# A change to a kernel

A Trainium2 kernel in Tile. Each change is traced through the code before it is run; then its result is given, and at the end why.

## The inputs

From the reference program:

~~~python
kernel_name = 'mk_conv_attn_hybrid_d2_conv_nchw128_f0d9c6'
~~~

The reference program's inputs, by name, type and shape:

~~~text
x: float32 [4, 128, 64, 64]
L0_conv_Wq: float32 [64, 128]
L0_conv_sq: float32 [64]
L0_conv_bq: float32 [64]
L0_conv_Wk: float32 [64, 128]
L0_conv_sk: float32 [64]
L0_conv_bk: float32 [64]
L0_conv_Wvg: float32 [256, 128]
L0_conv_svg: float32 [256]
L0_conv_bvg: float32 [256]
L0_conv_Wp: float32 [128, 128]
L0_conv_sp: float32 [128]
L0_conv_bp: float32 [128]
L1_attn_W: float32 [128, 128]
L1_attn_b: float32 [128]
L1_ffn_W: float32 [128, 128]
L1_ffn_V: float32 [128, 128]
L1_ffn_gamma: float32 [128]
L1_ffn_beta: float32 [128]
~~~

## The kernel

This version passes the check below. Parts that the changes do not touch are left out, as marked.

~~~python
from collections import deque
from contextlib import ExitStack
from functools import partial
import concourse.bass as bass
import concourse.tile as tile
from concourse import mybir
from concourse.masks import make_identity
from concourse._compat import with_exitstack
F32 = mybir.dt.float32
I32 = mybir.dt.int32
AF = mybir.ActivationFunctionType
ALU = mybir.AluOpType
AX = mybir.AxisListType
PSUM = bass.MemoryType.PSUM
DRAM = bass.MemoryType.DRAM
P = 128
B, C, N = 4, 128, 4096
DQ = 64
SCALE = DQ ** -0.5
GROUP = 4
NT = N // P
EPS_GN, EPS_LN, EPS_BN = 1e-5, 1e-5, 1e-5
QB = 512
NB = N // QB
NQ = QB // P
PAIRS = NT // 2
LAG = 2
SHIFT = 48.0
L, W = 32, 10
G = N // L
GB = QB // L
DEN_LO, DEN_HI = 2.0**-60, 2.0**100
TOL = 2.0**-18
SQ, BQ, SK, BK, SG, BG, GAMMA, BETA = range(8)
# ... lines 35 to 43 left out
):
# ... lines 45 to 47 left out
    const = ctx.enter_context(tc.tile_pool(name="const", bufs=1))
    dram = ctx.enter_context(tc.tile_pool(name="dram", bufs=1, space=DRAM))
    wxs_d = dram.tile([B, P, L // 2, G, 2], F32, name="wxs_d")
    t_d = dram.tile([B, NB, P, 4, NQ, 32], F32, name="t_d")
    turn_d = [dram.tile([P, QB], F32, name=f"turn{i}_d") for i in range(8)]
    t2_d = dram.tile([B, C, N], F32, name="t2_d")
    wx_d = dram.tile([B, C, N], F32, name="wx_d")
    w = const.tile([P, 8 * P], F32, name="w")
    w_q, w_k, w_v, w_g, w_p, w_a, w_f, v_t = (w[:, bass.ts(i, P)] for i in range(8))
    par = const.tile([P, 8], F32, name="par")
    bpc = const.tile([P, 1], F32, name="bpc")
    bc = const.tile([P, 4, P], F32, name="bc")
    def load():
        nc.sync.dma_start(w, wts)
        nc.sync.dma_start(par, cols)
        for i in (0, 1):
            nc.sync.dma_start(bc[:, i, :], rows[i, :].partition_broadcast(P))
        nc.sync.dma_start(bpc, rows[3:4, :].rearrange("a p -> p a"))
        for i in (2, 3):
            nc.sync.dma_start(bc[:, i, :], rows[i, :].partition_broadcast(P))
    def col(i):
        return par[:, i : i + 1]
    ident = const.tile([P, P], F32, name="ident")
    make_identity(nc, ident)
    gavg = const.tile([P, P], F32, name="gavg")
# ... lines 73 to 82 left out
    quart = const.tile([P, P], F32, name="quart")
# ... lines 84 to 94 left out
    own = const.tile([P, 4], F32, name="own")
    nc.vector.tensor_reduce(own, ident.rearrange("p (a i) -> p a i", a=4), AX.X, ALU.add)
    mhalf = const.tile([P, NQ], F32, name="mhalf")
    nc.gpsimd.memset(mhalf, -0.5)
    ones = const.tile([P, 1], F32, name="ones")
    nc.gpsimd.memset(ones, 1.0)
    shift = const.tile([P, 1], F32, name="shift")
    nc.gpsimd.memset(shift, -SHIFT)
    w_vs, w_ps = w_v, w_p
    par2 = const.tile([P, 2], F32, name="par2")
    def scales():
        nc.vector.tensor_mul(w_v, w_v, bc[:, 0, :])
        nc.vector.tensor_mul(w_p, w_p, bc[:, 2, :])
        nc.vector.tensor_scalar(par2, par[:, SG : BG + 1], 0.5, None, ALU.mult)
    def shifts():
        nc.vector.tensor_scalar(bpc, bpc, -1.0, None, ALU.add)
    def inv_sqrt(dst, var, eps):
        n = dst.shape[1]
        nc.gpsimd.tensor_scalar(dst, var, eps, None, ALU.add)
        nc.gpsimd.tensor_tensor(dst, dst, mhalf[:, :n], ALU.pow)
    par_ok = const.tile([P, 4], F32, name="par_ok")
    fast(
# ... lines 117 to 121 left out
    with ExitStack() as st:
        ps = st.enter_context(tc.tile_pool(name="ps_f", bufs=1, space=PSUM))
        bad = const.tile([1, 1], I32, name="bad")
        n_ok = ps.tile([1, 1], F32, tag="f", name="n_ok")
        nc.tensor.matmul(n_ok, lhsT=par_ok[:, 0:1], rhs=ones, start=True, stop=True)
        nc.vector.tensor_scalar(bad, n_ok, P - 0.5, None, ALU.is_lt)
    again = nc.values_load(bad[0:1, 0:1], min_val=0, max_val=1, skip_runtime_bounds_check_because="a comparison gives 0 or 1")
    with tc.If(again > 0):
        general(
# ... lines 131 to 134 left out
class Work:
    def __init__(self):
        self.now = 0
        self.chains = []
    def __len__(self):
        return len(self.chains)
    def add(self, tasks, behind=1, alone=False, first=False):
        before = [c for c in self.chains if not c["alone"]]
        chain = dict(
            tasks=deque(tasks), ready=self.now + tasks[0][0], count=0, behind=behind, alone=alone,
            before=before[-1] if before and not alone and not first else None,
        )
        self.chains.insert(0 if first else len(self.chains), chain)
    def may(self, c):
        b = c["before"]
        if c["ready"] > self.now:
            return False
        if b is None or not b["tasks"]:
            return True
        return c["behind"] is not None and b["count"] > c["count"] + c["behind"]
    def step(self, c):
        task = c["tasks"].popleft()[1]
        c["count"] += 1
        if c["tasks"]:
            c["ready"] = self.now + c["tasks"][0][0]
        else:
            self.chains.remove(c)
        task()
    def run(self):
        for c in self.chains:
            if self.may(c):
                self.step(c)
                return True
        return False
    def force(self):
        self.step(self.chains[0])
# ... lines 171 to 173 left out
):
    nc = tc.nc
    keep_ctx = ExitStack()
    keep = keep_ctx.enter_context(tc.tile_pool(name="keep", bufs=1))
    bn_st = keep.tile([P, B * NB, 6], F32, name="bn_st")
    den_all = keep.tile([P, 2 * B * NT], F32, name="den_all")
    mv = keep.tile([P, 2], F32, name="bn_mv")
    gain = keep.tile([P, 1], F32, name="gain")
    bias = keep.tile([P, 1], F32, name="bias")
    first_y = keep.tile([P, 1], F32, name="first_y")
    half = keep.tile([P, 1], F32, name="half")
    nc.gpsimd.memset(half, 0.5)
    first_bias = keep.tile([P, 1], F32, name="first_bias")
    with ExitStack() as st:
        big = st.enter_context(tc.tile_pool(name="big", bufs=1))
        ep = st.enter_context(tc.tile_pool(name="ep", bufs=4))
        accp = st.enter_context(tc.tile_pool(name="accp", bufs=1))
        work = st.enter_context(tc.tile_pool(name="work", bufs=1))
        stat = st.enter_context(tc.tile_pool(name="stat", bufs=4))
        ps_o = keep_ctx.enter_context(tc.tile_pool(name="ps_o", bufs=3, space=PSUM))
        ps_m = keep_ctx.enter_context(tc.tile_pool(name="ps_m", bufs=1, space=PSUM))
        scores_ctx = ExitStack()
        ps_s = scores_ctx.enter_context(tc.tile_pool(name="ps_s", bufs=2, space=PSUM))
        ahead: deque = deque()
        pending = Work()
        def nothing():
            if ahead:
                ahead.popleft()()
        done = set()
        def flush(until=None):
            while pending and until not in done:
                pending.force()
        def attention(score_mm, bias, scale, weigh, finish, need):
            fifo: deque = deque()
            o = None
            def pop():
                nonlocal o
                n, p, e, acc = fifo.popleft()
                if p == 0:
                    o = None
                o = weigh(o, n, p, e)
                if p == PAIRS - 1:
                    finish(n, o, acc)
            for n in range(NB):
                acc = first = None
                for p in range(PAIRS):
                    need(n, p)
                    ps = ps_s.tile([P, 2, QB], F32, tag="s", name="ps")
# ... lines 222 to 224 left out
                    e = ep.tile([P, 2, QB], F32, tag="e", name="e")
                    nc.scalar.activation(e, ps, AF.Exp, scale=scale)
                    if p == 0:
                        first = e
                    elif p == 1:
                        acc = accp.tile([P, 2, QB], F32, tag="acc", name="acc", bufs=2)
                        nc.vector.tensor_tensor(acc, first, e, ALU.add)
                    else:
                        nc.vector.tensor_tensor(acc, acc, e, ALU.add)
                    fifo.append((n, p, e, acc))
                    if len(fifo) > LAG:
                        pop()
                        if p == 0:
                            pop()
                    if ahead:
                        ahead.popleft()()
                    else:
                        pending.run()
                    pending.now += 1
            while fifo:
                pop()
        def halves(lhsT, rhs):
            cols = rhs.shape[-1]
            m = ps_s.tile([P, 2, QB], F32, tag="s", name="m2")
            for r in range(2):
                rs = bass.ts(r, DQ)
                nc.tensor.matmul(m[:, r, :cols], lhsT=lhsT[rs], rhs=rhs[rs], start=True, stop=True)
            return m[:, 0, :cols], m[:, 1, :cols]
        def turn_out(blocks, dst):
            d = work.tile([P, 4, NQ, 32], F32, tag="d", name="d", bufs=2)
            turned = nc.vector.transpose(d.rearrange("q a j i -> q j a i"), blocks)
            if n_moves == 1:
                tc.keep_in_program_order(turned)
            for f in range(4):
                nc.sync.dma_start(
                    dst.rearrange("(a i) m -> i a m", a=4)[:, :, bass.ts(f, P)],
                    d[bass.ts(f, 32)].rearrange("i a j k -> i a (j k)"),
                )
        def move(blocks, dst):
            nonlocal n_moves
            via = turn_d[n_moves % len(turn_d)]
            n_moves += 1
            turn_out(blocks, via)
            nc.sync.dma_start(dst, via)
        n_moves = 0
        def layernorm(src, dst):
            mv = stat.tile([P, NQ, 2], F32, tag="mv", name="mv")
            rstd = stat.tile([P, NQ], F32, tag="rstd", name="rstd")
            sums: deque = deque()
            for j in range(NQ):
                s6 = stat.tile([P, 6], F32, tag="s6", name="s6")
                nc.vector.bn_stats(s6, src[j])
                sums.append((mv[:, j, :], s6))
                if j > 0:
                    nc.vector.bn_aggr(*sums.popleft())
            nc.vector.bn_aggr(*sums.popleft())
            inv_sqrt(rstd, mv[:, :, 1], EPS_LN)
            for j in range(NQ):
                nc.vector.tensor_scalar(
                    dst[j], src[j], mv[:, j, 0:1], rstd[:, j : j + 1],
                    ALU.subtract, ALU.mult,
                )
        def tiles(t):
            return [t[:, :, j, :] for j in range(NQ)]
        def flat(t):
            return t.rearrange("q p j i -> q (p j i)")
        def quarters(t):
            return [t[:, j, :].rearrange("q (p i) -> q p i", p=4) for j in range(NQ)]
        def both(first, second):
            def run():
                first()
                second()
            return run
        def prepare(b, bank):
            nxt = keep.tile([P, 4 * N], F32, tag="next", name="nxt")
# ... lines 300 to 302 left out
            mv = stat.tile([P, 2], F32, tag="gmv", name="gmv", bufs=2)
            dev = stat.tile([P, 3], F32, tag="gdev", name="gdev", bufs=2)
            s6 = stat.tile([P, 8, 6], F32, tag="gs6", name="gs6", bufs=1)
# ... lines 306 to 308 left out
            def stats(i):
                for j in range(2 * i, 2 * i + 2):
                    nc.vector.bn_stats(s6[:, j, :], xg[:, bass.ts(j, 512)])
            def mean():
                nc.vector.bn_aggr(mv, s6.rearrange("p a b -> p (a b)"))
                m = ps_m.tile([P, 1], F32, tag="m", name="gm")
                nc.tensor.matmul(m, lhsT=gavg, rhs=mv[:, 0:1], start=True, stop=True)
                nc.vector.tensor_copy(dev[:, 0:1], m)
                nc.vector.tensor_sub(dev[:, 1:2], mv[:, 0:1], dev[:, 0:1])
                nc.vector.scalar_tensor_tensor(
                    dev[:, 1:2], dev[:, 1:2], dev[:, 1:2], mv[:, 1:2], ALU.mult, ALU.add
                )
            def variance():
                m = ps_m.tile([P, 1], F32, tag="m", name="gv")
                nc.tensor.matmul(m, lhsT=gavg, rhs=dev[:, 1:2], start=True, stop=True)
                nc.vector.tensor_copy(dev[:, 2:3], m)
                inv_sqrt(dev[:, 2:3], dev[:, 2:3], EPS_GN)
            def normalise(i):
                xs = xg[:, bass.ts(i, N // 8)]
                normed = nc.vector.tensor_scalar(
                    xs, xs, dev[:, 0:1], dev[:, 2:3], ALU.subtract, ALU.mult
                )
                if b == 0 and i % 4 > 0:
                    tc.keep_in_program_order(normed)
            def product(ch, m):
                nc.tensor.matmul(m, lhsT=wt["qk"], rhs=xg[:, bass.ts(ch, 512)], start=True, stop=True)
            lo, hi = slice(0, DQ), slice(DQ, P)
            def queries_of(ch, m):
                cs = bass.ts(ch, 512)
                nc.vector.tensor_scalar(
                    q[lo, cs], m[lo, :], par[lo, SQ : SQ + 1], par[lo, BQ : BQ + 1],
                    ALU.mult, ALU.add,
                )
                nc.scalar.activation(
                    q[hi, cs], m[lo, :], AF.Identity, bias=par[lo, BQ : BQ + 1],
                    scale=par[lo, SQ : SQ + 1],
                )
            def keys_of(ch, m, at=slice(0, 512)):
                ks = k[lo if ch < 4 else hi, bass.ts(ch % 4, 512)]
                nc.vector.tensor_scalar(
                    ks[:, at], m[hi, at], par[hi, SK : SK + 1], par[hi, BK : BK + 1],
                    ALU.mult, ALU.add,
                )
            def queries_keys(ch):
                m = bank(False)
                product(ch, m)
                queries_of(ch, m)
                keys_of(ch, m)
# ... lines 357 to 389 left out
            def gate(ch):
                cs = bass.ts(ch, 512)
                m = bank(ch % 2 == 0)
                nc.tensor.matmul(m, lhsT=wt["g"], rhs=xg[:, cs], start=True, stop=True)
                nc.scalar.activation(
                    xg[:, cs], m, AF.Tanh, bias=par2[:, 1:2], scale=par2[:, 0:1]
                )
                nc.vector.tensor_scalar(xg[:, cs], xg[:, cs], 0.5, 0.5, ALU.mult, ALU.add)
# ... lines 398 to 411 left out
        def layer0(b, gate, q, k, v, need):
            h = big.tile([P, NT, C], F32, tag="h", name="h")
            qt = big.tile([P, N], F32, tag="qt", name="qt")
            def score_mm(n, p, half):
                r = bass.ts(half, DQ)
                return k[r, bass.ts(p, P)], q[r, bass.ts(n, QB)]
            def weigh(o, n, p, e):
                if o is None:
                    o = [ps_o.tile([P, QB], F32, tag="o", name=f"o{r}") for r in range(2)]
                for h in range(2):
                    for r in range(2):
                        rs = bass.ts(r, DQ)
                        nc.tensor.matmul(
                            o[r], lhsT=v[rs, p + h * PAIRS, :], rhs=e[rs, h, :],
                            start=(p == 0 and h == 0), stop=(p == PAIRS - 1 and h == 1),
                        )
                return o
            def finish(n, o, acc):
                cs, ts = bass.ts(n, QB), bass.ts(n, NQ)
                og = work.tile([P, QB], F32, tag="og", name="og")
                nc.scalar.copy(og, o[1])
                nc.vector.tensor_tensor(og, o[0], og, ALU.add)
                nc.vector.tensor_tensor(og, og, gate[:, cs], ALU.mult)
                rinv = stat.tile([P, NQ], F32, tag="rinv", name="rinv")
                xb = work.tile([P, QB], F32, tag="xb", name="xb")
                t = work.tile([P, 4, NQ, 32], F32, tag="t", name="t", bufs=2)
                yt = work.tile([P, 4, NQ, 32], F32, tag="h2", name="yt")
                nc.sync.dma_start(xb, x[b, :, cs])
                biased = nc.gpsimd.tensor_scalar(xb, xb, bpc, None, ALU.add)
                if b == 0 and n == 0:
                    tc.keep_in_program_order(biased)
                sub = stat.tile([P, 4, NQ], F32, tag="sub", name="sub", bufs=2)
                def sums():
                    half, blocks = acc[:, 0, :], acc[:, 1, :]
                    nc.vector.tensor_tensor(half, half, blocks, ALU.add)
                    nc.vector.transpose(blocks, half)
                    nc.vector.tensor_reduce(
                        sub, blocks.rearrange("q (f j k) -> q f j k", j=NQ, f=4), AX.X, ALU.add
                    )
                    move(xb.rearrange("c (f j k) -> c j f k", j=NQ, f=4), flat(t))
                def denominators():
                    m0, m1 = halves(quart, sub.rearrange("q f j -> q (f j)"))
                    tot = stat.tile([P, 4, NQ], F32, tag="tot", name="tot", bufs=2)
                    both = tot.rearrange("q f j -> q (f j)")
                    nc.vector.tensor_copy(both, m0)
                    nc.vector.tensor_tensor(both, both, m1, ALU.add)
                    nc.vector.tensor_tensor(
                        tot, tot,
                        own.rearrange("q (f j) -> q f j", j=1).to_broadcast([P, 4, NQ]), ALU.mult,
                    )
                    den = den_all[:, b * NT + n * NQ : b * NT + (n + 1) * NQ]
                    nc.vector.tensor_reduce(den, tot.rearrange("q f j -> q j f"), AX.X, ALU.add)
                    nc.vector.reciprocal(rinv, den)
                def projection():
                    m0, m1 = halves(wt["ps"], og)
                    nc.scalar.copy(og, m1)
                    nc.vector.tensor_tensor(og, m0, og, ALU.add)
                    move(og.rearrange("c (f j k) -> c j f k", j=NQ, f=4), flat(yt))
                def tokens():
                    for j in range(NQ):
                        nc.vector.scalar_tensor_tensor(
                            t[:, :, j, :], yt[:, :, j, :], rinv[:, j : j + 1], t[:, :, j, :],
                            ALU.mult, ALU.add,
                        )
                    nc.sync.dma_start(t_d[b, n], t)
                    layernorm(tiles(t), quarters(h[:, ts, :]))
                    move(h[:, ts, :].rearrange("q j (p i) -> q j p i", p=4), qt[:, cs])
                    hn = h[:, ts, :].rearrange("q j c -> q (j c)")
                    nc.gpsimd.tensor_scalar(hn, hn, 1.0, None, ALU.add)
                    done.add((b, n))
                pending.add([(0, sums), (4, denominators), (2, projection), (4, tokens)], behind=None)
            attention(score_mm, None, SCALE, weigh, finish, need)
            return h, qt
        def layer1(b, h, qt):
            oacc = big.tile([P, NB, QB], F32, tag="oacc", name="oacc")
            dd = big.tile([P, 2, NQ * QB], F32, tag="dd", name="dd")
            tt = big.tile([P, 3, NQ * QB], F32, tag="tt", name="tt")
# ... lines 489 to 496 left out
            def queries(n):
                cs = bass.ts(n, QB)
                m = ps_m.tile([P, QB], F32, tag="m", name="mq")
                moved = qt[:, cs].rearrange("c (p j k) -> c j p k", j=NQ, p=4)
                nc.tensor.matmul(m, lhsT=wt["a"], rhs=moved, start=True, stop=True)
                nc.scalar.copy(qt[:, cs], m)
# ... lines 503 to 520 left out
            def order(n):
                return [0, 1] if b == B - 1 and n == 0 else list(range(n, -1, -1))
            def turns(n, a):
                return a < n and not (b == B - 1 and n == 1)
            def upper(n, a):
                return a == n > 0
            STEPS = [[slice(0, 512), slice(512, 896)], [slice(0, 256), slice(256, 384)]]
            def columns(n, a, i, half, e):
                if upper(n, a):
                    j = 2 * i + half
                    return slice(j * P, QB), e.rearrange("p a b -> p (a b)")[:, STEPS[i][half]]
                return slice(0, QB), e[:, half, :]
            def packed(d, n, a):
                if upper(n, a):
                    return d[:, : 4 * 6 * 32].rearrange("q (f s j) -> q f s j", f=4, s=6)
                return d.rearrange("q (f b k j) -> q f b k j", f=4, b=NQ, k=NQ)
# ... lines 537 to 554 left out
            def send(n, a, d, t, queue, fs):
                size = (6 if upper(n, a) else 16) * 32
                for p in range(4):
                    for f in fs:
                        queue.dma_start(
                            t[bass.ts(f, 32), bass.ts(p, size)], d[bass.ts(p, 32), bass.ts(f, size)]
                        )
            def own_products():
                _, n, t, o = own_turned.popleft()
                assert any(f[0] == n for f in fifo)
                t = t[:, : 4 * 6 * 32].rearrange("q (p s k) -> q p s k", p=4, s=6)
                for j, s in ((3, 3), (2, 1), (1, 0)):
                    nc.tensor.matmul(
                        o[:, : j * P], lhsT=h[:, NQ * n + j, :],
                        rhs=t[:, :, s : s + j, :].rearrange("q p k j -> q k p j"),
                        start=False, stop=False,
                    )
            def direct():
                n, a, i, e, o = fifo.popleft()
                for half in range(2):
                    cols, es = columns(n, a, i, half, e)
                    nc.tensor.matmul(
                        o[:, cols], lhsT=h[:, NQ * a + 2 * i + half, :], rhs=es,
                        start=(a == order(n)[0] and i == 0 and half == 0),
                        stop=(a == order(n)[-1] and i == 1 and half == 1),
                    )
                if a == order(n)[-1] and i == 1:
                    part(n, o)
            def reversed_products():
                _, n, a, t = turned.popleft()
                ot = ps_o.tile([P, QB], F32, tag="o", name="ot")
                for j in range(NQ):
                    nc.tensor.matmul(
                        ot, lhsT=h[:, NQ * n + j, :],
                        rhs=t.rearrange("q (p b k j) -> q b k p j", p=4, b=NQ, k=NQ)[:, j],
                        start=(j == 0), stop=(j == NQ - 1),
                    )
                part(a, ot)
            def part(n, o):
                if n in begun:
                    nc.vector.tensor_tensor(oacc[:, n, :], oacc[:, n, :], o, ALU.add)
                else:
                    nc.vector.tensor_copy(oacc[:, n, :], o)
                begun.add(n)
                parts[n] += 1
                if parts[n] == NB - n - (b == B - 1 and n == 0):
                    finish(n)
            def finish_moved(n):
                cs = bass.ts(n, QB)
                rinv = stat.tile([P, NQ], F32, tag="rinv", name="rinv")
                t = ot = th = None
                def sums():
                    nonlocal t, ot
                    t = work.tile([P, 4, NQ, 32], F32, tag="t", name="t1", bufs=2)
                    nc.sync.dma_start(t, t_d[b, n])
                    ot = work.tile([P, 4, NQ, 32], F32, tag="og", name="otk")
                    move(oacc[:, n, :].rearrange("c (j f k) -> c j f k", j=NQ, f=4), flat(ot))
                def tokens():
                    nonlocal th
                    reciprocals(n, ot.rearrange("q p j i -> q j p i"), AX.XY, rinv)
                    for j in range(NQ):
                        nc.vector.scalar_tensor_tensor(
                            t[:, :, j, :], ot[:, :, j, :], rinv[:, j : j + 1], t[:, :, j, :],
                            ALU.mult, ALU.add,
                        )
                    h2 = work.tile([P, 4, NQ, 32], F32, tag="h2", name="h2m")
                    layernorm(tiles(t), tiles(h2))
                    th = work.tile([P, QB], F32, tag="th", name="thm")
                    move(h2.rearrange("q p j i -> q j p i"), th)
                    turn_out(t.rearrange("q p j i -> q j p i"), t2_d[b, :, cs])
                def inputs():
                    recurrence_inputs(n, th, ps_m.tile([P, QB], F32, tag="m", name="mw"))
                pending.add([(0, sums), (8, tokens), (8, inputs)])
            def reciprocals(n, o, axes, rinv):
                at = (B + b) * NT + n * NQ
                den = den_all[:, at : at + NQ]
                nc.vector.tensor_reduce(den, o, axes, ALU.add)
                nc.vector.tensor_scalar(den, den, 1.0 / C, None, ALU.mult)
                nc.vector.reciprocal(rinv, den)
            def recurrence_inputs(n, th, m):
                nc.tensor.matmul(m, lhsT=wt["f"], rhs=th, start=True, stop=True)
                nc.vector.bn_stats(bn_st[:, b * NB + n, :], m)
                m = m.rearrange("p (g i s) -> p i g s", i=L // 2, s=2)
                if b == B - 1 and n == 0:
                    last_inputs.append(m)
                elif b == B - 1:
                    nc.vector.tensor_copy(wxs[:, :, b, bass.ts(n, GB), :], m)
                else:
                    wx = work.tile([P, L // 2, GB, 2], F32, tag="wx", name="wx")
                    nc.vector.tensor_copy(wx, m)
                    nc.sync.dma_start(wxs_d[b, :, :, bass.ts(n, GB), :], wx)
            def finish(n):
                if b < B - 1 or n >= 4:
                    return finish_moved(n)
                cs = bass.ts(n, QB)
                rinv = stat.tile([P, NQ], F32, tag="rinv", name="rinv")
                t = work.tile([P, 4, NQ, 32], F32, tag="t", name="t1", bufs=2)
                if b == B - 1 and n == 0:
                    one, two = (ep.tile([P, 2, QB], F32, tag="e", name="last") for _ in range(2))
                    h2, t1 = (one[:, r, :].rearrange("q (j c) -> q j c", j=NQ) for r in range(2))
                    th = two[:, 0, :]
                    def bank():
                        return ps_o.tile([P, QB], F32, tag="o", name="ml")
                else:
                    h2 = work.tile([P, NQ, C], F32, tag="h2", name="h2")
                    th = work.tile([P, QB], F32, tag="th", name="th")
                    t1 = work.tile([P, NQ, C], F32, tag="og", name="t1b")
                    def bank():
                        return ps_m.tile([P, QB], F32, tag="m", name="m1")
                nc.sync.dma_start(t, t_d[b, n])
                def tokens():
                    m = bank().rearrange("q (j c) -> q j c", j=NQ)
                    for j in range(NQ):
                        nc.tensor.transpose(m[:, j, :], oacc[:, n, bass.ts(j, P)], ident)
                    if b == B - 1 and n == 0:
                        take_banks()
                    reciprocals(n, m, AX.X, rinv)
                    for j in range(NQ):
                        nc.vector.scalar_tensor_tensor(
                            t1[:, j, :].rearrange("q (p i) -> q p i", p=4),
                            m[:, j, :].rearrange("q (p i) -> q p i", p=4), rinv[:, j : j + 1],
                            t[:, :, j, :], ALU.mult, ALU.add,
                        )
                    layernorm(quarters(t1), quarters(h2))
                def result():
                    turn_out(t1.rearrange("q j (p i) -> q j p i", p=4), t2_d[b, :, cs])
                def turn():
                    m = bank()
                    for j in range(NQ):
                        nc.tensor.transpose(m[:, bass.ts(j, P)], h2[:, j, :], ident)
                    nc.scalar.copy(
                        th.rearrange("c (p j k) -> c j p k", j=NQ, p=4),
                        m.rearrange("c (j p k) -> c j p k", j=NQ, p=4),
                    )
                    result()
                def inputs():
                    recurrence_inputs(n, th, bank())
                if b == B - 1 and n == 0:
                    pending.add([(0, tokens)], first=True)
                    pending.add([(0, turn), (0, inputs)])
                elif b == B - 1 and n == 1:
                    pending.add([(0, tokens), (4, turn), (2, inputs)])
                elif b == B - 1 and n < 4:
                    pending.add([(0, tokens), (2, turn), (2, inputs)])
                else:
                    pending.add([(0, tokens), (8, turn), (2, inputs)])
            for n in [NB - 2, NB - 1] + list(range(NB - 3, -1, -1)):
                o = None
# ... lines 703 to 705 left out
                for a in order(n):
# ... lines 707 to 710 left out
                    for i in range(2):
                        ps = ps_s.tile([P, 2, QB], F32, tag="s", name="ps")
                        e = ep.tile([P, 2, QB], F32, tag="e", name="e")
                        if a == n == 0 and i == 1:
                            quarter(n, ps, e, before)
                        else:
                            width = 0
                            for half in range(2):
# ... lines 719 to 729 left out
                            )
                            if turns(n, a) or upper(n, a):
                                turn_tiles(n, a, i, e, packed(d, n, a))
                        if unsent:
                            unsent.popleft()()
                        before = e
                        if o is None:
                            o = ps_o.tile([P, QB], F32, tag="o", name="o")
                        if n == NB - 2 and i == 0 and a > 0:
                            queries(a - 1)
                        elif n == NB - 2 and a == 0 and i == 1:
                            flush((b, NB - 1))
                            queries(NB - 1)
                        fifo.append((n, a, i, e, o))
                        clock += 1
                        if own_turned and own_turned[0][0] <= clock:
                            own_products()
                        if len(fifo) > LAG:
                            direct()
                            if a == order(n)[0] and i == 0:
                                direct()
                        if turned and turned[0][0] <= clock:
                            reversed_products()
                        if not pending.run():
                            nothing()
                        pending.now += 2
                    if turns(n, a) or upper(n, a):
                        own = 3 if upper(n, a) else 2
                        send(n, a, d, t, nc.sync, range(own))
                        for f in range(own, NQ):
                            unsent.append(partial(send, n, a, d, t, nc.scalar, (f,)))
                    if upper(n, a):
                        own_turned.append((clock + 3, n, t, o))
                    elif turns(n, a):
                        turned.append((clock + 4, n, a, t))
            while unsent:
                unsent.popleft()()
# ... lines 767 to 770 left out
            for _ in turned:
                pending.add([(0, reversed_products)], alone=True)
        HB = B // 2
        banks = [[None] * 3 for _ in range(2)]
        last_inputs = []
        ordered = ExitStack()
        def mark(m, cols):
            nc.tensor.matmul(
                m[:, :cols], lhsT=ident, rhs=bc.rearrange("p a c -> p (a c)")[:, :cols],
                start=True, stop=True, skip_group_check=True,
            )
        def take_banks():
            scores_ctx.close()
            ps_r = keep_ctx.enter_context(tc.tile_pool(name="ps_r", bufs=1, space=PSUM))
            for i in (1, 2):
                for r in range(2):
                    banks[r][i] = ps_r.tile([P, QB], F32, tag=f"r{r}{i}", name="ps_r")
            banks[0][0] = ps_o.tile([P, QB], F32, tag="o", name="ps_r")
            banks[1][0] = ps_m.tile([P, QB], F32, tag="m", name="ps_r")
            for r in range(2):
                for i in range(3):
                    mark(banks[r][i], HB * G)
            busy(4)
        def busy(times):
            for _ in range(times):
                mark(banks[0][0], QB)
        def own_bank(_):
            return ps_m.tile([P, 512], F32, tag="m", name="mp")
        def first_bank(spare):
            return ps_o.tile([P, QB], F32, tag="o", name="po") if spare else own_bank(spare)
        parts0, norm, chunks, gates = prepare(0, first_bank)
        load()
        def warm(cols):
            m = ps_o.tile([P, QB], F32, tag="o", name="warm")
            nc.tensor.matmul(
                m[:, :cols], lhsT=ident, rhs=parts0[0][:, 1536 : 1536 + cols], start=True, stop=True
            )
# ... lines 808 to 823 left out
        def need(n, p):
            if n == 0:
                while p // 4 > 0 and n_ahead - len(ahead) < 4 * (p // 4):
                    ahead.popleft()()
        for b in range(B):
# ... lines 829 to 834 left out
            else:
                wxs = keep.tile([P, L // 2, B, G, 2], F32, tag="next", name="wxs")
# ... lines 837 to 859 left out
    with ExitStack() as st:
        scan = st.enter_context(tc.tile_pool(name="scan", bufs=1))
        t2 = scan.tile([P, B, N], F32, name="t2s")
        for b in range(B):
            nc.sync.dma_start(t2[:, b, :], t2_d[b])
        y = scan.tile([P, L // 2, B, G, 2], F32, name="y")
        state = scan.tile([P, B, G + 1], F32, name="state")
# ... lines 867 to 869 left out
        def bank(k, s):
            return banks[s][k % 3][:, : HB * G].rearrange("p (b g) -> p b g", g=G)
        def at(tile_, i, bs):
            return tile_[:, i // 2, bs, :, i % 2]
        def preload(k):
            if k < len(steps):
                for s, bs in enumerate(halves):
                    nc.vector.tensor_scalar(bank(k, s), at(wxs, steps[k], bs), gain, None, ALU.mult)
# ... lines 878 to 908 left out
        ok = scan.tile([P, 2, 2 * B * NT], F32, name="ok")
# ... lines 910 to 913 left out
        gap = scan.tile([P, B, G - 1], F32, name="gap")
# ... lines 915 to 920 left out
def general(tc, x, out, t2_d, wx_d, weights, col, par, bc, ident, gavg, inv_sqrt):
    nc = tc.nc
    w_q, w_k, w_vs, w_g, w_ps, w_a, w_f, v_t = weights
    QB = 256
    NQ = QB // P
    NB = N // QB
    KC = 1024
    NC = N // KC
    CS = 256
    LS = 128
    ctx = ExitStack()
    keep = ctx.enter_context(tc.tile_pool(name="gkeep", bufs=1))
    bn_st = keep.tile([P, B * NB, 6], F32, name="gbn_st")
    with ExitStack() as st:
        big = st.enter_context(tc.tile_pool(name="g_big", bufs=1))
        pp = st.enter_context(tc.tile_pool(name="g_pp", bufs=14))
        ptp = st.enter_context(tc.tile_pool(name="g_ptp", bufs=3))
        work = st.enter_context(tc.tile_pool(name="g_work", bufs=2))
        stat = st.enter_context(tc.tile_pool(name="g_stat", bufs=8))
        ps_s = st.enter_context(tc.tile_pool(name="g_ps_s", bufs=2, space=PSUM))
        ps_t = st.enter_context(tc.tile_pool(name="g_ps_t", bufs=2, space=PSUM))
        ps_o = st.enter_context(tc.tile_pool(name="g_ps_o", bufs=1, space=PSUM))
        ps_m = st.enter_context(tc.tile_pool(name="g_ps_m", bufs=1, space=PSUM))
        pending: deque = deque()
        def pop():
            if pending:
                pending.popleft()()
        def flush():
            while pending:
                pop()
        def attention(score_mm, scale, v, key_tile, finish):
            def scores(n, s):
                mx = stat.tile([P, NC], F32, tag="mx", name="mx")
                ls = stat.tile([P, NC], F32, tag="ls", name="ls")
                chunks = []
                for c in range(NC):
                    ps = ps_s.tile([P, 2, 512], F32, tag="s", name="ps")
# ... lines 958 to 960 left out
                    p = pp.tile([P, KC], F32, tag="p", name="p")
# ... lines 962 to 967 left out
                nmax = stat.tile([P, 1], F32, tag="nmax", name="nmax")
# ... lines 969 to 973 left out
                rinv = stat.tile([P, 1], F32, tag="rinv", name="rinv")
# ... lines 975 to 977 left out
            def weigh(o, probs, s, alone):
                pairs = [(c, j) for c in (2 * s, 2 * s + 1) for j in range(0, KC // P, 2)]
                ready: deque = deque()
                def products():
                    c, j, pt = ready.popleft()
                    for i in range(2):
                        nc.tensor.matmul(
                            o, lhsT=v[:, key_tile(c, j + i), :], rhs=pt[:, i, :],
                            start=(c == 0 and j + i == 0),
                            stop=(c == NC - 1 and j + i == KC // P - 1),
                        )
                for m, (c, j) in enumerate(pairs):
                    tp = ps_t.tile([P, 2, QB], F32, tag="t", name="tp")
# ... lines 991 to 995 left out
                    pt = ptp.tile([P, 2, QB], F32, tag="pt", name="pt")
# ... lines 997 to 1008 left out
            for n in range(NB + 1):
                now = []
                for s in range(NQ):
                    if n < NB:
                        now.append(scores(n, s))
                    if before is not None:
                        if s == 0:
                            o = ps_o.tile([P, QB], F32, tag="o", name="o")
# ... lines 1017 to 1020 left out
        def layernorm(src, dst):
            mv = stat.tile([P, NQ, 2], F32, tag="mv", name="mv")
            rstd = stat.tile([P, NQ], F32, tag="rstd", name="rstd")
            for j in range(NQ):
                s6 = stat.tile([P, 6], F32, tag="s6", name="s6")
                nc.vector.bn_stats(s6, src[:, j, :])
                nc.vector.bn_aggr(mv[:, j, :], s6)
            inv_sqrt(rstd, mv[:, :, 1], EPS_LN)
            for j in range(NQ):
                nc.vector.tensor_scalar(
                    dst[:, j, :], src[:, j, :], mv[:, j, 0:1], rstd[:, j : j + 1],
                    ALU.subtract, ALU.mult,
                )
        def group_norm(b):
            xb = big.tile([P, N], F32, tag="x", name="xb")
            for i in range(2):
                nc.sync.dma_start(xb[:, bass.ts(i, N // 2)], x[b, :, bass.ts(i, N // 2)])
            xg = big.tile([P, N], F32, tag="xg", name="xg")
            mv = stat.tile([P, 2], F32, tag="gmv", name="gmv")
            dev = stat.tile([P, 3], F32, tag="gdev", name="gdev")
            def stats():
                s6 = stat.tile([P, 8, 6], F32, tag="gs6", name="gs6", bufs=1)
                for i in range(8):
                    nc.vector.bn_stats(s6[:, i, :], xb[:, bass.ts(i, 512)])
                nc.vector.bn_aggr(mv, s6.rearrange("p a b -> p (a b)"))
            def mean():
                m = ps_m.tile([P, 1], F32, tag="m", name="gm")
                nc.tensor.matmul(m, lhsT=gavg, rhs=mv[:, 0:1], start=True, stop=True)
                nc.vector.tensor_copy(dev[:, 0:1], m)
                nc.vector.tensor_sub(dev[:, 1:2], mv[:, 0:1], dev[:, 0:1])
                nc.vector.scalar_tensor_tensor(
                    dev[:, 1:2], dev[:, 1:2], dev[:, 1:2], mv[:, 1:2], ALU.mult, ALU.add
                )
            def normalise():
                m = ps_m.tile([P, 1], F32, tag="m", name="gv")
                nc.tensor.matmul(m, lhsT=gavg, rhs=dev[:, 1:2], start=True, stop=True)
                nc.vector.tensor_copy(dev[:, 2:3], m)
                inv_sqrt(dev[:, 2:3], dev[:, 2:3], EPS_GN)
                nc.vector.tensor_scalar(
                    xg, xb, dev[:, 0:1], dev[:, 2:3], ALU.subtract, ALU.mult
                )
            return xb, xg, [stats, mean, normalise]
        def project(xg):
            q = big.tile([P, N], F32, tag="q", name="q")
            k = big.tile([P, N // 2], F32, tag="k", name="k")
            v = big.tile([P, NT, P], F32, tag="v", name="v")
            for ch in range(N // 512):
                cs = bass.ts(ch, 512)
                ps = ps_s.tile([P, 2, 512], F32, tag="s", name="pqk")
# ... lines 1070 to 1079 left out
                pv = ps_s.tile([P, 2, 512], F32, tag="s", name="pvg")
# ... lines 1081 to 1097 left out
        def layer0(xb, gate, q, k, v):
            t = big.tile([P, NT, C], F32, tag="t", name="t")
            h = big.tile([P, NT, C], F32, tag="h", name="h")
            qt = big.tile([P, N], F32, tag="qt", name="qt")
            def score_mm(i, c, half):
                r = bass.ts(half, DQ)
                return q[r, bass.ts(i, P)], k[r, bass.ts(c, 512)]
            def key_tile(c, j):
                return (c + 4 * (j // 4)) * 4 + j % 4
            def finish(n, o, rinv):
                cs, ts = bass.ts(n, QB), bass.ts(n, NQ)
                og = work.tile([P, QB], F32, tag="og", name="og")
                nc.vector.tensor_tensor(og, o, gate[:, cs], ALU.mult)
                def tokens():
                    m = ps_m.tile([P, 2 * NQ, P], F32, tag="m", name="mt")
                    for j in range(NQ):
                        nc.tensor.transpose(m[:, j, :], xb[:, bass.ts(n * NQ + j, P)], ident)
                    for j in range(NQ):
                        nc.tensor.matmul(
                            m[:, NQ + j, :], lhsT=og[:, bass.ts(j, P)], rhs=w_ps,
                            start=True, stop=True,
                        )
                    nc.vector.tensor_tensor(
                        t[:, ts, :], m[:, :NQ, :], bc[:, 3:4, :].to_broadcast([P, NQ, P]), ALU.add
                    )
                    for j in range(NQ):
                        tj = t[:, n * NQ + j, :]
                        nc.vector.scalar_tensor_tensor(
                            tj, m[:, NQ + j, :], rinv[j], tj, ALU.mult, ALU.add
                        )
                    layernorm(t[:, ts, :], h[:, ts, :])
                ht = work.tile([P, QB], F32, tag="ht", name="ht")
                def turn():
                    m = ps_m.tile([P, QB], F32, tag="m", name="mh")
                    for j in range(NQ):
                        nc.tensor.transpose(m[:, bass.ts(j, P)], h[:, n * NQ + j, :], ident)
                    nc.scalar.copy(ht, m)
                def queries():
                    m = ps_m.tile([P, QB], F32, tag="m", name="mq")
                    nc.tensor.matmul(m, lhsT=w_a, rhs=ht, start=True, stop=True)
                    nc.vector.tensor_copy(qt[:, cs], m)
                pending.extend([tokens, turn, queries])
            attention(score_mm, SCALE, v, key_tile, finish)
            return t, h, qt
        def layer1(b, t, h, qt):
            def score_mm(i, c, half):
                return qt[:, bass.ts(i, P)], qt[:, bass.ts(2 * c + half, 512)]
            def key_tile(c, j):
                return c * (KC // P) + j
            def finish(n, o, rinv):
                cs, ts = bass.ts(n, QB), bass.ts(n, NQ)
                og = work.tile([P, QB], F32, tag="og", name="oa")
                nc.vector.tensor_copy(og, o)
                h2 = work.tile([P, NQ, C], F32, tag="h2", name="h2")
                th = work.tile([P, 2, QB], F32, tag="th", name="th")
                def tokens():
                    m = ps_m.tile([P, NQ, P], F32, tag="m", name="mt")
                    for j in range(NQ):
                        nc.tensor.transpose(m[:, j, :], og[:, bass.ts(j, P)], ident)
                    for j in range(NQ):
                        tj = t[:, n * NQ + j, :]
                        nc.vector.scalar_tensor_tensor(
                            tj, m[:, j, :], rinv[j], tj, ALU.mult, ALU.add
                        )
                    layernorm(t[:, ts, :], h2)
                def turn():
                    m = ps_m.tile([P, 2, QB], F32, tag="m", name="mh")
                    for j in range(NQ):
                        nc.tensor.transpose(m[:, 0, bass.ts(j, P)], t[:, n * NQ + j, :], ident)
                        nc.tensor.transpose(m[:, 1, bass.ts(j, P)], h2[:, j, :], ident)
                    nc.scalar.copy(th, m)
                    nc.sync.dma_start(t2_d[b, :, cs], th[:, 0, :])
                def inputs():
                    m = ps_m.tile([P, QB], F32, tag="m", name="mw")
                    nc.tensor.matmul(m, lhsT=w_f, rhs=th[:, 1, :], start=True, stop=True)
                    wx = work.tile([P, QB], F32, tag="wx", name="wx")
                    nc.vector.tensor_copy(wx, m)
                    nc.vector.bn_stats(bn_st[:, b * NB + n, :], wx)
                    nc.sync.dma_start(wx_d[b, :, cs], wx)
                pending.extend([tokens, turn, inputs])
            attention(score_mm, 1.0, h, key_tile, finish)
        xb, xg, steps = group_norm(0)
# ... lines 1180 to 1190 left out
    scan = ctx.enter_context(tc.tile_pool(name="g_scan", bufs=2))
    ps_r = ctx.enter_context(tc.tile_pool(name="g_ps_r", bufs=2, space=PSUM))
    mv = keep.tile([P, 2], F32, name="gbn_mv")
    nc.vector.bn_aggr(mv, bn_st.rearrange("p a b -> p (a b)"))
    gain = keep.tile([P, 1], F32, name="ggain")
# ... lines 1196 to 1198 left out
    for ck in range(N // CS):
        cs = bass.ts(ck, CS)
        wx = scan.tile([P, B, CS], F32, tag="wx", name="wxc")
        nc.sync.dma_start(wx, wx_d[:, :, cs].rearrange("b h n -> h b n"))
        t2 = scan.tile([P, B, CS], F32, tag="t2", name="t2c")
        nc.sync.dma_start(t2, t2_d[:, :, cs].rearrange("b h n -> h b n"))
        wn = scan.tile([P, CS, B], F32, tag="wn", name="wn")
# ... lines 1206 to 1209 left out
        y = scan.tile([P, CS, B], F32, tag="y", name="y")
        for part in range(CS // LS):
            ps = ps_r.tile([P, LS, B], F32, tag="r", name="ps_r")
# ... lines 1213 to 1227 left out
def kernel(**inputs):
# ... lines 1229 to 1256 left out
    for name, a in given.items():
        a = _np.ascontiguousarray(a)
        arrays[f"in_{name}_dram"] = a
        args.append(nc.dram_tensor(f"in_{name}_dram", a.shape, _mybir.dt.from_np(a.dtype), kind="ExternalInput").ap())
    args.append(nc.dram_tensor("out_0_dram", (B, C, N), F32, kind="ExternalOutput").ap())
# ... lines 1262 to 1266 left out
~~~

## The check

Each version is built for the chip and then run in the instruction-level simulator with its race detector on. The run must end, and the outputs must be finite and agree with the reference within bounds. A version can fail by a data race, a semaphore race, a deadlock, NaN or inf, wrong values, a read of memory that it has not written, or a refusal by the build. The simulator fills memory that was never written with NaN and refuses most reads of bytes that still belong to an earlier tile. Tile gives a tile its slot at its first write; tiles of one tag take their slots in the order in which the code first writes them, while other ready work may be reordered; a deadlock over slots is found when the kernel is built.

## Change 1, to the kernel above

~~~diff
--- before.py
+++ after.py
@@ -268,6 +268,8 @@
             nc.sync.dma_start(dst, via)
         n_moves = 0
         def layernorm(src, dst):
+            statistics(src)(dst)
+        def statistics(src):
             mv = stat.tile([P, NQ, 2], F32, tag="mv", name="mv")
             rstd = stat.tile([P, NQ], F32, tag="rstd", name="rstd")
             sums: deque = deque()
@@ -279,11 +281,13 @@
                     nc.vector.bn_aggr(*sums.popleft())
             nc.vector.bn_aggr(*sums.popleft())
             inv_sqrt(rstd, mv[:, :, 1], EPS_LN)
-            for j in range(NQ):
-                nc.vector.tensor_scalar(
-                    dst[j], src[j], mv[:, j, 0:1], rstd[:, j : j + 1],
-                    ALU.subtract, ALU.mult,
-                )
+            def scaled(dst):
+                for j in range(NQ):
+                    nc.vector.tensor_scalar(
+                        dst[j], src[j], mv[:, j, 0:1], rstd[:, j : j + 1],
+                        ALU.subtract, ALU.mult,
+                    )
+            return scaled
         def tiles(t):
             return [t[:, :, j, :] for j in range(NQ)]
         def flat(t):
@@ -602,7 +606,7 @@
             def finish_moved(n):
                 cs = bass.ts(n, QB)
                 rinv = stat.tile([P, NQ], F32, tag="rinv", name="rinv")
-                t = ot = th = None
+                t = ot = th = scaled = None
                 def sums():
                     nonlocal t, ot
                     t = work.tile([P, 4, NQ, 32], F32, tag="t", name="t1", bufs=2)
@@ -610,21 +614,24 @@
                     ot = work.tile([P, 4, NQ, 32], F32, tag="og", name="otk")
                     move(oacc[:, n, :].rearrange("c (j f k) -> c j f k", j=NQ, f=4), flat(ot))
                 def tokens():
-                    nonlocal th
+                    nonlocal scaled
                     reciprocals(n, ot.rearrange("q p j i -> q j p i"), AX.XY, rinv)
                     for j in range(NQ):
                         nc.vector.scalar_tensor_tensor(
                             t[:, :, j, :], ot[:, :, j, :], rinv[:, j : j + 1], t[:, :, j, :],
                             ALU.mult, ALU.add,
                         )
+                    scaled = statistics(tiles(t))
+                def normalised():
+                    nonlocal th
                     h2 = work.tile([P, 4, NQ, 32], F32, tag="h2", name="h2m")
-                    layernorm(tiles(t), tiles(h2))
+                    scaled(tiles(h2))
                     th = work.tile([P, QB], F32, tag="th", name="thm")
                     move(h2.rearrange("q p j i -> q j p i"), th)
                     turn_out(t.rearrange("q p j i -> q j p i"), t2_d[b, :, cs])
                 def inputs():
                     recurrence_inputs(n, th, ps_m.tile([P, QB], F32, tag="m", name="mw"))
-                pending.add([(0, sums), (8, tokens), (8, inputs)])
+                pending.add([(0, sums), (9, tokens), (2, normalised), (5, inputs)])
             def reciprocals(n, o, axes, rinv):
                 at = (B + b) * NT + n * NQ
                 den = den_all[:, at : at + NQ]
@@ -759,7 +766,7 @@
                         for f in range(own, NQ):
                             unsent.append(partial(send, n, a, d, t, nc.scalar, (f,)))
                     if upper(n, a):
-                        own_turned.append((clock + 3, n, t, o))
+                        own_turned.append((clock + (4 if n > 1 else 3), n, t, o))
                     elif turns(n, a):
                         turned.append((clock + 4, n, a, t))
             while unsent:
~~~

### Trace

1. Hunks in order.
   - `layernorm` becomes `statistics(src)(dst)`. `statistics` keeps stat tags `mv`, `rstd` and `s6` (4 slots each) and returns `scaled`.
   - `finish_moved` gains the captured name `scaled`.
   - Its `tokens` stops after the statistics. A new `normalised` writes `h2`, `th`, the move and the `t2_d` store (work tags `h2`, `th`, `d`).
   - The chain becomes delays 0, 9, 2, 5, four tasks where there were three (0, 8, 8).
   - `own_products` falls due at `clock + 4` for n > 1. It touches a `tt` slice, `o` in tag `o`, and `h`.

2. Names. `layernorm` calls `statistics`, defined just below it in the same scope, before any call at run time. In `finish_moved`, `scaled` starts as None. `tokens` declares `nonlocal scaled` and assigns it, and `normalised` reads it one task later in the same chain, since `step` pops tasks in order. `th` is assigned in `normalised` and read in `inputs`. `t` and `ot` are assigned in `sums`. All are bound before use. `src` is the list `tiles(t)`, and `scaled` indexes `src[j]` and `dst[j]` as before. The operands are the same VectorE instruction, with its two [P,1] scalars both F32.

3. Could `t` change between the statistics and the scaling? The token updates of `t` precede `statistics`. The later accesses are reads by `scaled` and by `turn_out`. The slot stays with this tile until its last access, so nothing overwrites it.

4. Could four `mv`/`rstd` slots be too few now that they live across two tasks? `may` demands `b["count"] > c["count"] + 1`. A following moved chain at count 1 needs its predecessor at 3, so its `tokens` comes after the predecessor's `normalised`. At most one statistics result is waiting, or two with a direct `finish` chain beside it. `s6` is consumed inside the call. Four slots suffice.

5. Single-slot tags between two moved chains A and B.
   - `og`: B's `sums` needs A at count 2, so after A's `tokens`, the last reader of A's `ot`.
   - `h2` and `th`: B's `normalised` (count 2) needs A's count above 3, that is A finished, including `inputs`, the last reader of `th`.
   - `t`, two slots: C's `sums` needs B's `tokens`, which needs A's `normalised`, the last use of A's `t`.

   No crossed order arises among moved chains.

6. Does the last batch cross tags where direct chains (n < 4) write `t` at `finish`? Number the iterations of layer 1: n=6 takes 0-13, n=7 14-29, n=5 30-41, n=4 42-51, n=3 52-59, n=2 60-65, n=1 66-69, and n=0 from 70. The last two direct products of a block pop at the next block's first iteration. `pending.now` adds 2 per iteration, so delays 9, 2, 5 take 5, 1, 3 iterations.
   - Block 6 finishes at about 21 (reversed product of 7 onto 6): sums 21, tokens 26, normalised 27, inputs 30.
   - Block 7 finishes at 30: 31, 36, 37, 40.
   - Block 5 finishes at 42: 42, 47, 48, 51.
   - Block 4 finishes at 52: 52, 57, 58, 61.
   - Block 3 finishes at 60 and loads its `t` at once. Block 5's slot is past its last use and block 4 has the other.

   The feared order, `t` of 3 and 2 both ahead of block 4's `t`, does not occur: block 4's `sums` ran at 52.

7. Block 3's `tokens` may run at 60, between block 4's `normalised` and `inputs`. It writes `t1b` (`og`, released by block 4's tokens) and `h2` (released by block 4's move). Its `th` is written only in `turn`, which runs after block 4's `inputs` at 61. In `ps_m` the bank of `tokens` is consumed before `mw` is written. Blocks 2 and 1 finish at 66 and 70, each after its predecessor has drained.

8. The other batches carry chains into the next layer 0, whose `finish(0)` writes `og` immediately and whose chain is `behind=None`. If the last moved `sums` came later than that write, its `ot` would wait for `og`, whose `projection` queues behind it, and a cycle would follow. Blocks 4 and 3: block 3 runs at 60, 65, 66, 69. Block 2 finishes at 66 but yields to block 3, so its sums fall at 67. With layer 1 starting at now = 0, it ends at now = 144. From there now grows by 1: tokens 2 at 144, sums 1 at 145, normalised 2 at 146, inputs 2 at 151, tokens 1 at 154, sums 0 at 155, normalised 1 at 156, inputs 1 at 161, tokens 0 at 164, inputs 0 at 171. Layer 0's `finish(0)` comes at its iteration 32, now = 176. `sums` 0 precedes it by about 21.

9. That count assumes `ahead` is empty, because layer 0 serves `ahead` before `pending`. The eight extra tasks also cost `nothing()` calls in layer 1. The lines filling `ahead`, and any flush between layers, are left out and not guessed at. On the printed lines it takes about 20 leftover entries to make the order cross. `tokens` 0 slipping past `og`'s write is harmless: it needs neither `og` nor `ps_o`, so it can be scheduled while `og` waits.

10. `own_products`: it is appended with clock start+2, due start+6, so it runs in iteration start+5. For n=2 (six iterations) that is the block's last. The `assert` finds entries of n in `fifo`, and the `stop=True` product pops at start+6, afterwards. The `start=True` product over all 512 columns popped at start+2, so the Trainium skill's PSUM rule holds: that `first_mm` clears the bank's bits, and later flagless products add. n=1 keeps 3, running at start+4, before the `direct()` pops of that iteration. The delay of 4 would have tripped the assert there; the conditional excludes it.

11. Is the `tt` slice still intact at start+5? The remaining `send` for f=3 leaves at start+2. `tt` has three slices and a step of `a` takes two iterations. The slot choice is in left-out lines, but ordinary turned slices already wait `clock + 4`, the same age. A rotation through three would refill at the end of iteration start+7, after the read in code, and Tile orders the write after it.

12. Weighing: every shared tag keeps an order that can be met, and the arithmetic is unchanged. The riskiest new access is `th`, written in `normalised` while the previous chain may still owe `inputs`; `return c["behind"] is not None and b["count"] > c["count"] + c["behind"]` closes it. The residual risk is the slot cycle of steps 8 and 9 through unseen `ahead` lengths. The forecast is that the version should pass.

Verdict before the run: it passes the check (chance of passing: 83 in 100).

### Result

The version passed the check.

## Why change 1 passed

A near version deadlocked:

~~~text
DeadlockException: Deadlock detected!
Tile xb_4636 (needed by I-4639, InstDMACopy from kernel.py::443) is waiting for a slot of tag 'xb' (without tag= or offset=, a tile's tag is its name) of pool 'work' (bufs=1); all of that tag's slots are held by xb_4382.
Tile nxt_6148 (needed by I-6152, InstDMACopy from kernel.py::312) is waiting for a slot of tag 'next' of pool 'keep' (bufs=1); all of that tag's slots are held by nxt_2166.
Tile otk_4471 (needed by I-4478, InstDMACopy from kernel.py::268) is waiting for a slot of tag 'og' of pool 'work' (bufs=1); all of that tag's slots are held by og_4377.
[cut]
~~~

From that version to this one:

~~~diff
--- before.py
+++ after.py
@@ -139,5 +139,5 @@
     def __len__(self):
         return len(self.chains)
-    def add(self, tasks, behind=2, alone=False, first=False):
+    def add(self, tasks, behind=1, alone=False, first=False):
         before = [c for c in self.chains if not c["alone"]]
         chain = dict(
@@ -632,5 +632,5 @@
                 def inputs():
                     recurrence_inputs(n, th, ps_m.tile([P, QB], F32, tag="m", name="mw"))
-                pending.add([(0, sums), (10, tokens), (3, normalised), (8, inputs)])
+                pending.add([(0, sums), (9, tokens), (2, normalised), (5, inputs)])
             def reciprocals(n, o, axes, rinv):
                 at = (B + b) * NT + n * NQ
@@ -652,5 +652,5 @@
                     nc.sync.dma_start(wxs_d[b, :, :, bass.ts(n, GB), :], wx)
             def finish(n):
-                if b < B - 1 or n >= 3:
+                if b < B - 1 or n >= 4:
                     return finish_moved(n)
                 cs = bass.ts(n, QB)
~~~

The tightest place is the single `og` slot (`work`, `bufs=1`) at the batch boundary. Block 0's `sums` must first-write `otk` before the next batch's layer 0 `finish` first-writes its `og`; the kernel text and the message decide this. `PAIRS = NT // 2` is 16, so `finish(0)` comes at iteration 16 of layer 0, now = 160. Taking `ahead` as empty (its filling is left out), `behind=1` lets `sums` follow the predecessor's `tokens`: block 1's `sums` falls at 145, its `tokens` at 154, block 0's `sums` at 155, five earlier.

The near version's `behind=2` makes `sums` wait for the predecessor's `normalised`. With delays 10 and 3, block 2 runs `tokens` at 146 and `normalised` at 149, block 1 runs 150, 160 and 163, and block 0's `sums` falls at 164, after `og`. The message shows this: `otk_4471` waits for `og`, held by `og_4377`. That slot is freed through `projection`, whose chain has `behind=None` and likely waits on tags that block 0 must use first. `xb` and `next` wait behind it.

By the same count either hunk alone still puts block 0's `sums` before `og`, at 157 (`behind=1` alone) or 159 (the delays alone) (not run). The third hunk matters only when `b == B - 1`, so it does not bear on this batch.

On a chip. No chip run of this version is shown, and a pass in the simulator leaves that open.

The trace in hindsight. The forecast was right. Step 8 decided it: it found this cycle and placed block 0's `sums` correctly at 155. Its words "finish(0) comes at its iteration 32, now = 176" are false: the iteration is 16, now = 160. "by about 21" is therefore false too: the lead is five. Step 9's "about 20 leftover entries" is false: on the same count five entries put `sums` at 160, where `finish` runs earlier in the same iteration. Its "The eight extra tasks also cost `nothing()` calls in layer 1" is false too: by step 8's own count the `normalised` tasks of blocks 2, 1 and 0 run in the next layer 0, so at most five fall in layer 1. Step 12 calls the new access to `th` the riskiest; the tightest place was `otk` in `og`. Step 9 rested on left-out lines for `ahead` and flushes. The pass shows that the order does not cross here; the actual length of `ahead` stays unseen.

To carry over. When tasks are split or delays and the `behind` distance change in a chain that uses single-slot tags, count the last chain's first write across the batch boundary against the next layer's first write of the same tag, deriving the loop length from its constants.
